# Reassigning the PSUM banks of the hidden and output stages in the closing update MLP, with the waits that go with them

A Trainium2 kernel in raw Bass, reviewed for correctness before it was run.

## The reference

~~~python
import numpy as np
import jax
import jax.numpy as jnp
def _softmax(x, axis=-1):
    return jax.nn.softmax(x, axis=axis)
def _gelu(x):
    return jax.nn.gelu(x, approximate=True)
def _silu(x):
    return jax.nn.silu(x)
def _sigmoid(x):
    return jax.nn.sigmoid(x)
def _layernorm(x, axis=-1, eps=1e-05):
    m = jnp.mean(x, axis=axis, keepdims=True)
    v = jnp.var(x, axis=axis, keepdims=True)
    return (x - m) / jnp.sqrt(v + eps)
def _scatter_add(tgt, idx, src, axis=0):
    return tgt.at[idx].add(src)
def _segment_sum(src, seg, n):
    return jax.ops.segment_sum(src, seg, n)
kernel_name = 'mk_gnn_resnorm_d2_gnn_r32_e14e48'
def setup_inputs(seed: int=0):
    np.random.seed(seed)
    _w = jnp.asarray
    def _rec_inputs():
        import jax
        import jax.numpy as jnp
        _gk = jax.random.key(seed)
        x = -0.0005121 + 1.001 * jax.random.normal(jax.random.fold_in(_gk, 1), (3125, 64), jnp.float32)
        src = jax.random.randint(jax.random.fold_in(_gk, 2), (100000,), 0, 3125, jnp.int32)
        dst = jnp.minimum((3125 * jax.random.uniform(jax.random.fold_in(_gk, 3), (100000,)) ** 2.0).astype(jnp.int32), 99999)
        _o = jnp.argsort(dst, stable=True)
        src = src[_o]
        dst = dst[_o]
        edge_attr_3 = 0.000669165 + 0.999965 * jax.random.normal(jax.random.fold_in(_gk, 11), (100000, 3), jnp.float32)
        edge_weight1 = jax.random.uniform(jax.random.fold_in(_gk, 13), (100000, 1), jnp.float32, 0.0, 9.99999)
        return (x, src, dst, edge_attr_3, edge_weight1)
    x, src, dst, edge_attr_3, edge_weight1 = _rec_inputs()
    def _L0_gnn_setup():
        import jax, jax.numpy as jnp
        import numpy as np
        N, E, L, HEADS, HID = (50000, 18750, 4, 8, 128)
        IN_C, OUT_C = (64, 64)
        D_HEAD = HID // HEADS
        def _layer_norm(x, g, b, eps=1e-05):
            m = jnp.mean(x, axis=-1, keepdims=True)
            v = jnp.mean((x - m) ** 2, axis=-1, keepdims=True)
            return (x - m) * jax.lax.rsqrt(v + eps) * g + b
        def _transformer_conv(h, src, dst, Wq, bq, Wk, bk, Wv, bv, Ws, bs, Wbeta):
            n, f = h.shape
            q = (h @ Wq.T + bq)[dst].reshape(-1, HEADS, D_HEAD)
            k = (h @ Wk.T + bk)[src].reshape(-1, HEADS, D_HEAD)
            v = (h @ Wv.T + bv)[src].reshape(-1, HEADS, D_HEAD)
            alpha = jnp.sum(q * k, axis=-1) / float(np.sqrt(D_HEAD))
            amax = jax.ops.segment_max(alpha, dst, num_segments=n)
            ex = jnp.exp(alpha - amax[dst])
            denom = jax.ops.segment_sum(ex, dst, num_segments=n)
            a = ex / (denom[dst] + 1e-16)
            out = jax.ops.segment_sum((a[:, :, None] * v).reshape(-1, f), dst, num_segments=n)
            x_r = h @ Ws.T + bs
            beta = jax.nn.sigmoid(jnp.concatenate([out, x_r, out - x_r], axis=-1) @ Wbeta.T)
            return beta * x_r + (1.0 - beta) * out
        def _forward(x, src, dst, Wi, bi, Wq, bq, Wk, bk, Wv, bv, Ws, bs, Wbeta, ln_g, ln_b, W1, b1, W2, b2, Wo, bo):
            h = jax.nn.gelu(x @ Wi.T + bi, approximate=False)
            for i in range(L):
                res = h
                h = _transformer_conv(h, src, dst, Wq[i], bq[i], Wk[i], bk[i], Wv[i], bv[i], Ws[i], bs[i], Wbeta[i])
                h = _layer_norm(h + res, ln_g[i], ln_b[i])
                res = h
                f = jax.nn.gelu(h @ W1[i].T + b1[i], approximate=False) @ W2[i].T + b2[i]
                h = f + res
            return h @ Wo.T + bo
        key = jax.random.key(seed)
        ks = jax.random.split(key, 24)
        rn = lambda k, shp, s=0.05: jax.random.normal(k, shp, jnp.float32) * s
        x = jax.random.normal(ks[0], (N, IN_C), jnp.float32)
        edge_index = jax.random.randint(ks[1], (2, E), 0, N, dtype=jnp.int64)
        return {'x': x, 'edge_index': edge_index, 'Wi': rn(ks[2], (HID, IN_C)), 'bi': jnp.zeros((HID,), jnp.float32), 'Wq': rn(ks[3], (L, HID, HID)), 'bq': jnp.zeros((L, HID), jnp.float32), 'Wk': rn(ks[4], (L, HID, HID)), 'bk': jnp.zeros((L, HID), jnp.float32), 'Wv': rn(ks[5], (L, HID, HID)), 'bv': jnp.zeros((L, HID), jnp.float32), 'Ws': rn(ks[6], (L, HID, HID)), 'bs': jnp.zeros((L, HID), jnp.float32), 'Wbeta': rn(ks[7], (L, 1, 3 * HID)), 'ln_g': jnp.ones((L, HID), jnp.float32), 'ln_b': jnp.zeros((L, HID), jnp.float32), 'W1': rn(ks[8], (L, 4 * HID, HID)), 'b1': jnp.zeros((L, 4 * HID), jnp.float32), 'W2': rn(ks[9], (L, HID, 4 * HID)), 'b2': jnp.zeros((L, HID), jnp.float32), 'Wo': rn(ks[10], (OUT_C, HID)), 'bo': jnp.zeros((OUT_C,), jnp.float32)}
    _L0_gnn_all = _L0_gnn_setup()
    _L0_gnn_in = {k: v for k, v in _L0_gnn_all.items() if k in ('Wi', 'bi', 'Wq', 'bq', 'Wk', 'bk', 'Wv', 'bv', 'Ws', 'bs', 'Wbeta', 'ln_g', 'ln_b', 'W1', 'b1', 'W2', 'b2', 'Wo', 'bo')}
    del _L0_gnn_all
    def _L1_gnn_setup():
        import jax, jax.numpy as jnp
        import numpy as np
        N, E, DIN, DOUT, NB = (50000, 25000, 64, 64, 16)
        MAX_RADIUS = 10.0
        key = jax.random.key(seed)
        ks = jax.random.split(key, 16)
        x = jax.random.normal(ks[0], (N, DIN), dtype=jnp.float32)
        edge_index = jax.random.randint(ks[1], (2, E), 0, N, dtype=jnp.int64)
        edge_vec = jax.random.normal(ks[2], (E, 3), dtype=jnp.float32)
        edge_len = jax.random.uniform(ks[3], (E, 1), dtype=jnp.float32) * MAX_RADIUS
        def lin(k, fan_in, fan_out):
            b = 1.0 / np.sqrt(fan_in)
            kw, kb = jax.random.split(k)
            W = jax.random.uniform(kw, (fan_in, fan_out), minval=-b, maxval=b, dtype=jnp.float32)
            bias = jax.random.uniform(kb, (fan_out,), minval=-b, maxval=b, dtype=jnp.float32)
            return (W, bias)
        mw1, mb1 = lin(ks[4], 2 * DIN + NB, 2 * DOUT)
        mw2, mb2 = lin(ks[5], 2 * DOUT, DOUT)
        uw1, ub1 = lin(ks[6], DIN + DOUT, DOUT)
        uw2, ub2 = lin(ks[7], DOUT, DOUT)
        ln_g = jnp.ones((DOUT,), dtype=jnp.float32)
        ln_b = jnp.zeros((DOUT,), dtype=jnp.float32)
        return {'x': x, 'edge_index': edge_index, 'edge_vec': edge_vec, 'edge_len': edge_len, 'mw1': mw1, 'mb1': mb1, 'mw2': mw2, 'mb2': mb2, 'uw1': uw1, 'ub1': ub1, 'uw2': uw2, 'ub2': ub2, 'ln_g': ln_g, 'ln_b': ln_b}
    _L1_gnn_all = _L1_gnn_setup()
    _L1_gnn_in = {k: v for k, v in _L1_gnn_all.items() if k in ('mw1', 'mb1', 'mw2', 'mb2', 'uw1', 'ub1', 'uw2', 'ub2', 'ln_g', 'ln_b')}
    del _L1_gnn_all
    return {'x': x, 'src': src, 'dst': dst, 'edge_attr_3': edge_attr_3, 'edge_weight1': edge_weight1, 'L0_gnn_Wi': _L0_gnn_in['Wi'], 'L0_gnn_bi': _L0_gnn_in['bi'], 'L0_gnn_Wq': _L0_gnn_in['Wq'], 'L0_gnn_bq': _L0_gnn_in['bq'], 'L0_gnn_Wk': _L0_gnn_in['Wk'], 'L0_gnn_bk': _L0_gnn_in['bk'], 'L0_gnn_Wv': _L0_gnn_in['Wv'], 'L0_gnn_bv': _L0_gnn_in['bv'], 'L0_gnn_Ws': _L0_gnn_in['Ws'], 'L0_gnn_bs': _L0_gnn_in['bs'], 'L0_gnn_Wbeta': _L0_gnn_in['Wbeta'], 'L0_gnn_ln_g': _L0_gnn_in['ln_g'], 'L0_gnn_ln_b': _L0_gnn_in['ln_b'], 'L0_gnn_W1': _L0_gnn_in['W1'], 'L0_gnn_b1': _L0_gnn_in['b1'], 'L0_gnn_W2': _L0_gnn_in['W2'], 'L0_gnn_b2': _L0_gnn_in['b2'], 'L0_gnn_Wo': _L0_gnn_in['Wo'], 'L0_gnn_bo': _L0_gnn_in['bo'], 'L1_gnn_mw1': _L1_gnn_in['mw1'], 'L1_gnn_mb1': _L1_gnn_in['mb1'], 'L1_gnn_mw2': _L1_gnn_in['mw2'], 'L1_gnn_mb2': _L1_gnn_in['mb2'], 'L1_gnn_uw1': _L1_gnn_in['uw1'], 'L1_gnn_ub1': _L1_gnn_in['ub1'], 'L1_gnn_uw2': _L1_gnn_in['uw2'], 'L1_gnn_ub2': _L1_gnn_in['ub2'], 'L1_gnn_ln_g': _L1_gnn_in['ln_g'], 'L1_gnn_ln_b': _L1_gnn_in['ln_b']}
def reference(x, src, dst, edge_attr_3, edge_weight1, L0_gnn_Wi, L0_gnn_bi, L0_gnn_Wq, L0_gnn_bq, L0_gnn_Wk, L0_gnn_bk, L0_gnn_Wv, L0_gnn_bv, L0_gnn_Ws, L0_gnn_bs, L0_gnn_Wbeta, L0_gnn_ln_g, L0_gnn_ln_b, L0_gnn_W1, L0_gnn_b1, L0_gnn_W2, L0_gnn_b2, L0_gnn_Wo, L0_gnn_bo, L1_gnn_mw1, L1_gnn_mb1, L1_gnn_mw2, L1_gnn_mb2, L1_gnn_uw1, L1_gnn_ub1, L1_gnn_uw2, L1_gnn_ub2, L1_gnn_ln_g, L1_gnn_ln_b):
    import jax
    import jax.numpy as jnp
    def _L0_gnn_ref(x, edge_index, Wi, bi, Wq, bq, Wk, bk, Wv, bv, Ws, bs, Wbeta, ln_g, ln_b, W1, b1, W2, b2, Wo, bo):
        import jax, jax.numpy as jnp
        import numpy as np
        N, E, L, HEADS, HID = (50000, 18750, 4, 8, 128)
        IN_C, OUT_C = (64, 64)
        D_HEAD = HID // HEADS
        def _layer_norm(x, g, b, eps=1e-05):
            m = jnp.mean(x, axis=-1, keepdims=True)
            v = jnp.mean((x - m) ** 2, axis=-1, keepdims=True)
            return (x - m) * jax.lax.rsqrt(v + eps) * g + b
        def _transformer_conv(h, src, dst, Wq, bq, Wk, bk, Wv, bv, Ws, bs, Wbeta):
            n, f = h.shape
            q = (h @ Wq.T + bq)[dst].reshape(-1, HEADS, D_HEAD)
            k = (h @ Wk.T + bk)[src].reshape(-1, HEADS, D_HEAD)
            v = (h @ Wv.T + bv)[src].reshape(-1, HEADS, D_HEAD)
            alpha = jnp.sum(q * k, axis=-1) / float(np.sqrt(D_HEAD))
            amax = jax.ops.segment_max(alpha, dst, num_segments=n)
            ex = jnp.exp(alpha - amax[dst])
            denom = jax.ops.segment_sum(ex, dst, num_segments=n)
            a = ex / (denom[dst] + 1e-16)
            out = jax.ops.segment_sum((a[:, :, None] * v).reshape(-1, f), dst, num_segments=n)
            x_r = h @ Ws.T + bs
            beta = jax.nn.sigmoid(jnp.concatenate([out, x_r, out - x_r], axis=-1) @ Wbeta.T)
            return beta * x_r + (1.0 - beta) * out
        def _forward(x, src, dst, Wi, bi, Wq, bq, Wk, bk, Wv, bv, Ws, bs, Wbeta, ln_g, ln_b, W1, b1, W2, b2, Wo, bo):
            h = jax.nn.gelu(x @ Wi.T + bi, approximate=False)
            for i in range(L):
                res = h
                h = _transformer_conv(h, src, dst, Wq[i], bq[i], Wk[i], bk[i], Wv[i], bv[i], Ws[i], bs[i], Wbeta[i])
                h = _layer_norm(h + res, ln_g[i], ln_b[i])
                res = h
                f = jax.nn.gelu(h @ W1[i].T + b1[i], approximate=False) @ W2[i].T + b2[i]
                h = f + res
            return h @ Wo.T + bo
        src, dst = (edge_index[0], edge_index[1])
        return _forward(x, src, dst, Wi, bi, Wq, bq, Wk, bk, Wv, bv, Ws, bs, Wbeta, ln_g, ln_b, W1, b1, W2, b2, Wo, bo)
    def _L1_gnn_ref(x, edge_index, edge_vec, edge_len, mw1, mb1, mw2, mb2, uw1, ub1, uw2, ub2, ln_g, ln_b):
        import jax, jax.numpy as jnp
        import numpy as np
        N, E, DIN, DOUT, NB = (50000, 25000, 64, 64, 16)
        MAX_RADIUS = 10.0
        src, dst = (edge_index[0], edge_index[1])
        dist = edge_len[:, 0]
        centers = jnp.linspace(0.0, MAX_RADIUS, NB)
        width = (centers[1] - centers[0]) * 0.5
        rbf = jnp.exp(-(dist[:, None] - centers) ** 2 / (2.0 * width ** 2))
        msg_in = jnp.concatenate([x[src], x[dst], rbf], axis=-1)
        msg = jax.nn.silu(msg_in @ mw1 + mb1) @ mw2 + mb2
        agg = jax.ops.segment_sum(msg, dst, num_segments=x.shape[0])
        cnt = jax.ops.segment_sum(jnp.ones((dst.shape[0],), dtype=x.dtype), dst, num_segments=x.shape[0])
        agg = agg / jnp.maximum(cnt, 1.0)[:, None]
        upd_in = jnp.concatenate([x, agg], axis=-1)
        out = jax.nn.silu(upd_in @ uw1 + ub1) @ uw2 + ub2
        mu = out.mean(-1, keepdims=True)
        var = ((out - mu) ** 2).mean(-1, keepdims=True)
        out = (out - mu) * jax.lax.rsqrt(var + 1e-05) * ln_g + ln_b
        return out
    edge_index = jnp.stack([src, dst])
    x = _layernorm(x + _L0_gnn_ref(x, edge_index, L0_gnn_Wi, L0_gnn_bi, L0_gnn_Wq, L0_gnn_bq, L0_gnn_Wk, L0_gnn_bk, L0_gnn_Wv, L0_gnn_bv, L0_gnn_Ws, L0_gnn_bs, L0_gnn_Wbeta, L0_gnn_ln_g, L0_gnn_ln_b, L0_gnn_W1, L0_gnn_b1, L0_gnn_W2, L0_gnn_b2, L0_gnn_Wo, L0_gnn_bo), axis=-1)
    x = _layernorm(x + _L1_gnn_ref(x, edge_index, edge_attr_3, edge_weight1, L1_gnn_mw1, L1_gnn_mb1, L1_gnn_mw2, L1_gnn_mb2, L1_gnn_uw1, L1_gnn_ub1, L1_gnn_uw2, L1_gnn_ub2, L1_gnn_ln_g, L1_gnn_ln_b), axis=-1)
    return x
_drawn_inputs = setup_inputs
def setup_inputs(seed=0):
    import zlib
    import numpy as np
    out = dict(_drawn_inputs(seed))
    spreads = {'L0_gnn_bi': (0.0, 0.1),
     'L0_gnn_bq': (0.0, 0.8),
     'L0_gnn_bk': (0.0, 0.8),
     'L0_gnn_bv': (0.0, 0.1),
     'L0_gnn_bs': (0.0, 0.1),
     'L0_gnn_ln_g': (1.0, 0.2),
     'L0_gnn_ln_b': (0.0, 0.1),
     'L0_gnn_b1': (0.0, 0.1),
     'L0_gnn_b2': (0.0, 0.1),
     'L0_gnn_bo': (0.0, 0.1),
     'L1_gnn_ln_g': (1.0, 0.2),
     'L1_gnn_ln_b': (0.0, 0.1)}
    factors = {'edge_weight1': 8.0, 'L0_gnn_Wq': 2.845, 'L0_gnn_Wk': 2.912, 'L1_gnn_mb1': 5.833}
    for name, (base, spread) in spreads.items():
        noise = np.random.default_rng([zlib.crc32(name.encode()), seed]).standard_normal(out[name].shape)
        drawn = base * np.exp(spread * noise) if base else spread * noise
        out[name] = jnp.asarray(drawn.astype(out[name].dtype))
    for name, factor in factors.items():
        out[name] = (out[name] * factor).astype(out[name].dtype)
    return out
~~~

## The kernel before

This version failed with a data race:

~~~text
PsumBankConflict: PSUM bank conflict (core 0): Activation READ(bank1) and the earlier PE WRITE(bank1) both use PSUM bank 1, partitions 0-31, and nothing orders them: the earlier instruction is PE instruction #12615 and engine Activation is only synchronized with PE instructions through #12610. Two engines may not access one 2048-byte PSUM bank within the same 32-partition quadrant at the same time, reads included and whether or not their bytes overlap (here partitions 0-127 on PE and 0-127 on Activation): the bank is one single-ported RAM per partition and the hardware does not arbitrate. On trn2 the NEFF runs to completion and NRT reports TRAINIUM_NC_ERROR_TYPE_PSUM_COLLISION (NRT_EXEC_COMPLETED_WITH_ERR, code 1004), a colliding read can return corrupted data and a colliding Activation or DVE write is mostly dropped; measured for every pairing of a PE write, an Activation read or write and a DVE read or write in one block, clean across quadrants and across banks. Order the two with a semaphore wait, or put them on different banks. (neuron-cc's scheduler fences such pairs, in a pass concourse does not run; Tile serializes the accesses to each PSUM bank.)
Prior Instruction I-14996 :  PE Matmult out=[dt.float32@bank1_set+384:[[512, 128], [1, 64]]] in=[dt.float32@u_2_set:[[64, 65], [1, 64]], dt.float32@slots_set+13512:[[16896, 65], [1, 128]]] start_tensor_calc=True stop_tensor_calc=True tile_size=(128, 128) tile_position=(0, 0)  update:S[y_ps]++1
[cut]
~~~

Parts that the change does not touch are left out, as marked.

~~~python
from contextlib import ExitStack
import numpy as np
import concourse.bass as bass
from concourse import mybir
F32 = mybir.dt.float32
BF16 = mybir.dt.bfloat16
I32 = mybir.dt.int32
ALU = mybir.AluOpType
ACT = mybir.ActivationFunctionType
X = mybir.AxisListType.X
P = 128
N = 3125
E = 100000
L = 4
HEADS, DH = 8, 16
HID = HEADS * DH
NB = -(-N // P)
NPAD = NB * P
TILES = -(-E // P) + 2
PLACES = -(-E // P) + NB - 1
CH = 16
RING = 4
CHUNKS = -(-PLACES // CH)
V = CHUNKS * CH
VC = -(-V // P)
FULL, REM = CHUNKS // RING, CHUNKS % RING
G = 4
NG = CH // G
VW = DH + 1
KVW = HID + HEADS * VW
BW = 5
NI = NB // BW
NT = -(-NB // 4)
GW = BW * P
GA = BW * HEADS * VW
HALF = GW // 2
BIG = 1.0e30
RW = P + 4
SPAN = TILES
HEAD = 512
NEAR = RING
ROUNDS = 4
LAST_PLACES = PLACES - (CHUNKS - 1) * CH
LAST_NG = -(-LAST_PLACES // G)
START = (RING - 1) * NG + 1
NBASIS = 16
STACK = P // NBASIS
QS, BAND = 2 * HID, KVW
VEC0_W = 3 * HID
VEC1 = {"bo": 0, "mb1": 64, "mb2": 192, "ub1": 256, "ub2": 320, "g": 384, "b": 448}
VEC1_W = 512
XW = 65
FIN_W = P + 64 + XW + 1
ASKED = ((0, 0), (1, 0), (2, 0), (3, 0), (0, 1), (1, 1), (4, 0), (2, 1), (3, 1), (4, 1))
PARTS = ((0, 3), (3, 6), (6, 9), (9, 12), (12, 14), (14, 16))
WITHIN = [m for m, (_, end) in enumerate(PARTS) if end % G]
LAST_PARTS = [m for m, (first, _) in enumerate(PARTS) if first < LAST_PLACES]
LAST_HALVES = -(-LAST_PLACES // (CH // 2))
assert PARTS[LAST_PARTS[-1]][1] == LAST_PLACES and len(LAST_PARTS) > 1
assert LAST_HALVES == 1 and LAST_PARTS[0] in WITHIN and LAST_NG > 1
assert NB % BW == 0 and REM > 1 and FULL % ROUNDS == 0
def build_program(nc, a, out):
    with ExitStack() as ctx:
        def sb(name, shape, dt=F32):
            return ctx.enter_context(nc.sbuf_tensor(name, shape, dt))
        def sem(name):
            return ctx.enter_context(nc.semaphore(name))
        def sems(name, n):
            return [sem(f"{name}{k}") for k in range(n)]
        bank = [ctx.enter_context(nc.psum_tensor(f"bank{k}", [P, 512], F32)) for k in range(8)]
        kv_table = nc.dram_tensor("kv_table", [NPAD, KVW], F32, kind="Internal").ap()
        src_table = nc.dram_tensor("src_table", [NPAD, HID], F32, kind="Internal").ap()
        flat_dst = nc.dram_tensor("flat_dst", [VC * P * P + P], F32, kind="Internal").ap()
        flat_rst = nc.dram_tensor("flat_rst", [2, CH, VC * HEADS, RW], BF16, kind="Internal").ap()
        flat_len = nc.dram_tensor("flat_len", [VC * P * P], F32, kind="Internal").ap()
        flat_rel = nc.dram_tensor("flat_rel", [3, VC * P * P], BF16, kind="Internal").ap()
        ident = sb("ident", [P, P])
        eps = sb("eps", [P, BW])
        half_power = sb("half_power", [P, BW])
        guarded = sb("guarded", [P, BW])
        count = bank[4][:, 3 * P:4 * P]
        iota = sb("iota", [P, P])
        place = sb("place", [P, VC])
        centers = sb("centers", [P, 1])
        miss = sb("miss", [P, 1])
        spread = sb("spread", [3 * NG, NG, P], BF16)
        terms = sb("terms", [3 * NG, RING, G * P], BF16)
# ... lines 88 to 129 left out
        b_in = sb("b_in", [1, 2, HEADS, CH + 1])
        fb_out = sb("fb_out", [1, 2 * HEADS * (CH + 1) + 2])
        f_out, b_out = [fb_out[:, i * HEADS * (CH + 1):(i + 1) * HEADS * (CH + 1)].rearrange("p (h t) -> p h t", h=HEADS) for i in range(2)]
        c_out = fb_out[:, :].rearrange("p (a x) -> p a x", a=2)[:, :, 0:HEADS * (CH + 1)].rearrange("p a (h t) -> p a h t", h=HEADS)[:, :, :, 0:CH]
        c_row = sb("c_row", [1, 2, P])
        icol = sb("icol", [P, 2])
        gap = sb("gap", [1, HEADS])
        shift = sb("shift", [P, HEADS])
        scale = sb("scale", [P, HEADS])
        late = resets[:, :, :, :].rearrange("p a c e -> p (a c e)").bitcast(F32)
        rbf = late[:, 0:2 * CH // STACK * P].rearrange("p (a j e) -> p a j e", a=2, e=P)
        m_1c = late[:, 2 * CH // STACK * P:2 * CH // STACK * P + STACK * HID].rearrange("p (q k) -> p q k", q=STACK)
        at = [0]
        def node_tile(width):
            s = at[0]
            at[0] += width
            assert at[0] <= RING * CH * KVW
            return flat_slots[:, s:s + width]
        def rows_of(n, width=P):
            return node_tile(n * width).rearrange("p (b k) -> p b k", b=n)
        tsrc, t1, t2, dx = [rows_of(BW) for _ in range(4)]
        zT = [node_tile(GW) for _ in range(2)]
        assert at[0] <= CH * KVW
        kvst = rows_of(NB, KVW)
        assert at[0] >= (2 * CH + LAST_PLACES) * KVW
        g1 = [node_tile(4 * GW).rearrange("p (f k) -> p f k", f=4) for _ in range(2)][::-1]
        oh_f = oh[:, :, :, :].rearrange("p a c k -> p (a c k)")
        spare = rows_of(BW)
        o_c = [rows_of(BW), *[oh_f[:, CH // 2 * P + i * GW:CH // 2 * P + (i + 1) * GW].rearrange("p (b k) -> p b k", b=BW)
                              for i in range(NI - 1)]]
        waste_sq = o_c[0][:, :, 0:64]
        mean_of, var_of, inv_of = [[oh_f[:, 2 * GW + (m * 2 * NI + n) * BW:2 * GW + (m * 2 * NI + n + 1) * BW]
                                            for n in range(2 * NI)] for m in range(3)]
        fin = w_1[0:64, 0:FIN_W]
        m_2T, u_1b, mb2_rows, ub1_col = fin[:, 0:P], fin[:, P:P + 64], fin[:, P + 64:P + 64 + XW], fin[:, FIN_W - 1:FIN_W]
        m_2u = w_1[:, 3 * P:3 * P + 64]
        mean = [tsrc, t1, t2, dx, g1[1][:, 3, :].rearrange("p (b k) -> p b k", b=BW)]
        meanT = [zT[0], zT[1], *[g1[1][:, f, :] for f in range(3)]]
        hidden = [*[g1[0][0:XW, f, :] for f in range(4)], spare[0:XW, :, :].rearrange("p b k -> p (b k)")]
        y_ps_of = [bank[(1, 5)[i % 2]][:, P:P + BW * 64].rearrange("p (b k) -> p b k", b=BW) for i in range(NI)]
        y_rows = [kvst[:, i * BW:(i + 1) * BW, 0:64] for i in range(NI)]
        out_rows = [kvst[:, i * BW:(i + 1) * BW, 64:P] for i in range(NI)]
        den = rows_of(BW, HEADS)
        w02, w12 = sb("w02", [P, P]), sb("w12", [P, P])
        logit = sb("logit", [P, 3, NB])
        beta = sb("beta", [P, NB])
        waste = oh[:, 1, 0:BW, :]
        st = [sb(f"st{k}", [P, BW]) for k in range(7)]
        su_f = flat_slots[:, 0:TILES]
        su_i = flat_slots[:, TILES:2 * TILES].bitcast(I32)
        su_o = flat_slots[:, 2 * TILES:3 * TILES]
        row = flat_slots[:, 10500:10500 + 12 * (NB + 1)].rearrange("p (a b) -> p a b", a=12)
        rowi = flat_slots[:, 10900:10900 + 4 * (NB + 1)].bitcast(I32).rearrange("p (a b) -> p a b", a=4)
        vt = flat_slots[:, 11100:11100 + 4 * VC].rearrange("p (a b) -> p a b", a=4)
        vti = sb("vti", [P, VC], I32)
        flat_qs = qs[:, :, :].rearrange("p b k -> p (b k)")
        row_sets = flat_qs[:, 0:3 * VC * P].bitcast(I32).rearrange("p (c x) -> p c x", c=VC)
        rows_i, rows_d, rows_l = [row_sets[:, :, m * P:(m + 1) * P] for m in range(3)]
        rows_f = flat_qs[:, 3 * VC * P:4 * VC * P].rearrange("p (c e) -> p c e", c=VC)
        r_dst = oh_f[:, 0:VC * P].rearrange("p (c e) -> p c e", c=VC)
        r_rel = oh_f[:, 900:900 + VC * P].rearrange("p (c e) -> p c e", c=VC)
        r_ok = oh_f[:, 1800:1800 + VC * P].rearrange("p (c e) -> p c e", c=VC)
        r_prev = oh_f[:, 2700:2700 + VC * P].rearrange("p (c e) -> p c e", c=VC)
        all_ones = flat_slots[:, 11900:11900 + P]
        w_i = flat_slots[0:64, 11700:11700 + HID]
        r_next = r_ok
        r_words = flat_slots[:, 13000:13000 + VC * RW].rearrange("p (i c e) -> p i c e", i=2, c=VC)
        r_bf = flat_slots[:, 13000:13000 + VC * RW].bitcast(BF16).rearrange("p (i c e) -> p i c e", i=2, c=VC)
        below, chosen, diagonal = [flat_slots[:, 12030 + m * 30:12030 + m * 30 + NB + 1] for m in range(3)]
        full_rows, tail_count, head_count, total = [flat_slots[0:NB + 1, 12120 + m:12121 + m] for m in range(4)]
        limit_row, limit = flat_slots[:, 12130:12130 + NB + 1], flat_slots[:, 12160:12161]
        first_dst = flat_slots[:, 12161:12162]
        r_src = flat_slots[:, 15000:15000 + VC * P].rearrange("p (c e) -> p c e", c=VC)
        spread_f = flat_slots[0:3 * NG, 14000:14000 + NG * P].rearrange("p (j e) -> p j e", j=NG)
        r_terms = flat_slots[:, 11300:11300 + 3 * VC * P // 2].bitcast(BF16).rearrange("p (f c e) -> p f c e", f=3, c=VC)
        r_near = flat_qs[:, 4 * VC * P:5 * VC * P].rearrange("p (c e) -> p c e", c=VC)
        r_sq = flat_qs[:, 5 * VC * P:6 * VC * P].rearrange("p (c e) -> p c e", c=VC)
        edge_word = flat_slots[0:1, 11200:11202]
        ld_const, ld_count, ld_rows, ld_layer, ld_dst = sem("ld_const"), sem("ld_count"), sem("ld_rows"), sem("ld_layer"), sem("ld_dst")
# ... lines 209 to 284 left out
        def _(sp):
# ... lines 286 to 395 left out
            for i in range(NI - 1):
                sp.wait_ge(out_ready, START + i + 1)
                sp.dma_start(out[i * GW:(i + 1) * GW, :].rearrange("(b p) k -> p b k", p=P), out_rows[i]).then_inc(out_sent, 16)
            sp.wait_ge(out_ready, START + NI)
            full = (N // P) % BW
# ... lines 401 to 405 left out
        def _(pool):
# ... lines 407 to 447 left out
            def root(sums, out, nth):
# ... lines 449 to 451 left out
                pool.tensor_tensor(out, guarded[:, :], half_power[:, :], ALU.pow).then_inc(var_ans, 1)
            pool.wait_ge(acc_done, START + CH * (L * CHUNKS + CHUNKS - 3))
            for i in range(NI):
                pool.memset(hidden[i][64:XW, :], 1.0).then_inc(hid_one, 1)
            for nth, (i, m) in enumerate(ASKED):
                pool.wait_ge(var_ready, START + nth + 1)
                root(var_of[2 * i + m], inv_of[2 * i + m], nth)
        @block.scalar
        def _(act):
            def turned_onehots(g, j, groups=NG):
                act.wait_ge(sq_spread, START + NG * g + j + 1)
                act.wait_ge(q_spread, START + NG * g + max(j - 1, 0))
                act.activation(ohT[:, j % 2, :, :].rearrange("p a b -> p (a b)"), bank[j % 2][:, :], ACT.Relu,
                               bias=miss[:, 0:1], scale=-1.0).then_inc(ohT_made, counts_for(j, groups))
            def onehots(l, g, k, prior, halves):
                act.wait_ge(acc_done, START + CH * (l * CHUNKS + prior))
                for half in range(halves):
                    skipped = 2 - halves if half == halves - 1 else 0
                    for t in range(half * CH // 2, (half + 1) * CH // 2):
                        act.activation(oh[:, k % 2, t, :], iota[:, :], ACT.Abs, bias=rel_e[:, bass.ds((prior + 1) * CH + t, 1)],
                                       scale=-1.0).then_inc(oh_far, 1 + (skipped * CH // 2 if t == (half + 1) * CH // 2 - 1 else 0))
                    tiles = oh[:, k % 2, half * CH // 2:(half + 1) * CH // 2, :]
                    act.wait_ge(oh_far, START + CH * (l * (CHUNKS - 1) + prior) + (half + 1) * CH // 2)
                    act.activation(tiles, tiles, ACT.Relu, bias=1.0, scale=-1.0).then_inc(oh_made, 1 + skipped)
            def attend_step(l, i, k, ahead):
                g = l * CHUNKS + RING * i + k
# ... lines 478 to 508 left out
            def distances(nth, c, k):
                act.wait_ge(len_in[k % 2], 16 * nth)
                act.activation(rbf[:, k % 2, :, :], rbf[:, k % 2, :, :], ACT.Square, bias=centers[:, 0:1]).then_inc(sq_done, 1)
            def basis(c, k):
                act.wait_ge(sq_done, START + c + 1)
# ... lines 514 to 529 left out
            def silu(g, k, j, groups):
                act.wait_ge(spread_used, START + NG * g + j + 1)
                s = slots[:, k, j * G:(j + 1) * G, HID:2 * HID]
                act.activation(s, s, ACT.Silu).then_inc(silu_done, counts_for(j, groups))
            def deviation(out, width, sums=st[5]):
                return act.activation(out[:, :], sums[:, :], ACT.Sqrt, bias=eps[:, 0:1], scale=1.0 / width)
            def start_rows():
                act.wait_ge(ld_rows, 48)
                for m in range(2 * NI):
                    act.wait_ge(in_ps, START + m + 1)
                    act.activation(hT[m // 2][:, m % 2 * HALF:(m % 2 + 1) * HALF], bank[2 + m % 2][:, 0:HALF], ACT.Gelu,
                                   bias=b_i[:, 0:1]).then_inc(in_act, 1)
            def keep_rows(l):
                for n in range(NT):
# ... lines 544 to 556 left out
            def normed(l, i):
                r = NI * l + i
                act.wait_ge(h_new, START + 2 * NI * l + 2 * max(i - 1, 0))
                act.wait_ge(t_ps, START + r + 1)
                act.activation(zT[i % 2][:, 0:4 * P], bank[0][:, :], ACT.Identity, bias=cols[:, 5:6],
# ... lines 562 to 564 left out
            def feed(l, i):
                for k in range(8):
                    f, s = k // 2, k % 2
                    act.wait_ge(ffn_ps, START + 8 * (NI * l + i) + k + 1)
                    act.activation(g1[i % 2][:, f, s * HALF:(s + 1) * HALF], bank[k % 4][:, 0:HALF], ACT.Gelu,
                                   bias=cols[:, f:f + 1]).then_inc(ffn_act, 1)
            def turned_x(i):
                act.wait_ge(x_ps, START + i + 1)
                act.copy(xT_flag[:, i * GW:i * GW + 4 * P], bank[0][0:XW, :]).then_inc(x_out, 1)
                act.copy(xT_flag[:, i * GW + 4 * P:(i + 1) * GW], bank[1][0:XW, 0:P]).then_inc(x_out, 1)
            def sources(i):
                act.wait_ge(src_ps, START + i + 1)
# ... lines 577 to 597 left out
                gate(l, 2)
                gate(l, 3)
                for i in range(2, NI):
                    if last:
                        x_deviations(i - 2)
                    deviations(l, i)
                    if i == NI - 2:
                        gate(l, NI - 1)
                    normed(l, i)
                    feed(l, i)
                    if last:
                        turned_x(i - 2)
                        sources(i - 2)
                if last:
                    for i in (NI - 2, NI - 1):
                        x_deviations(i)
                        turned_x(i)
                        sources(i)
            start_rows()
            act.wait_ge(ld_const, 16 * 10)
            with act.Fori(0, L - 1) as l:
                layer(l, False)
            layer(L - 1, True)
            load_lengths(0, 0)
            distances(1, 0, 0)
            basis(0, 0)
            turned_onehots(L * CHUNKS, 0)
            turned_onehots(L * CHUNKS, 1)
            with act.Fori(0, FULL) as i:
                for k in range(RING):
                    message_step(i, k, True)
            for k in range(REM - 2):
                message_step(FULL, k, True)
            def means_turned(i):
                act.wait_ge(mean_ps, START + i + 1)
                act.copy(meanT[i][:, 0:4 * P], bank[0][:, :]).then_inc(mean_out, 1)
                act.copy(meanT[i][:, 4 * P:GW], bank[1][:, 0:P]).then_inc(mean_out, 1)
            def activated(i):
                act.wait_ge(hid_ps, START + i + 1)
                act.activation(hidden[i][0:64, 0:4 * P], bank[4 - i % 2 * 2][0:64, :], ACT.Silu, bias=ub1_col).then_inc(hid_act, 1)
                act.activation(hidden[i][0:64, 4 * P:GW], bank[5 - i % 2 * 2][0:64, 0:P], ACT.Silu, bias=ub1_col).then_inc(hid_act, 1)
            def squares(i, m):
                n = 2 * i + m
                if m == 0:
                    act.wait_ge(y_ps, START + i + 1)
                else:
                    act.wait_ge(y_mid, START + i + 1)
                for b in range(BW):
                    ins = act.activation(waste_sq[:, b, :], y_rows[i][:, b, :] if m else y_ps_of[i][:, b, :], ACT.Square, scale=0.125,
                                         accum_out=var_of[n][:, b:b + 1])
                ins.then_inc(var_ready, 1)
            C = CHUNKS - 2
            load_lengths(C + 1, REM - 1)
            for j in range(2):
                silu(L * CHUNKS + C, REM - 2, j, NG)
                turned_onehots(L * CHUNKS + C, j + 2)
            distances(RING // 2 * FULL + (REM - 1) // 2 + 1, C + 1, REM - 1)
            basis(C + 1, REM - 1)
            for j in range(2):
                turned_onehots(L * CHUNKS + C + 1, j, LAST_NG)
            for j in range(2, NG):
                silu(L * CHUNKS + C, REM - 2, j, NG)
            means_turned(0)
            silu(L * CHUNKS + C + 1, REM - 1, 0, LAST_NG)
            activated(0)
            silu(L * CHUNKS + C + 1, REM - 1, 1, LAST_NG)
            means_turned(1)
            squares(0, 0)
            for i in range(1, NI - 1):
                activated(i)
                means_turned(i + 1)
                squares(i, 0)
            squares(0, 1)
            activated(NI - 1)
            squares(1, 1)
            squares(NI - 1, 0)
            for i in range(2, NI):
                squares(i, 1)
        @block.tensor
        def _(pe):
            def spread_terms(g, turn, k, j, groups=NG):
                pe.wait_ge(terms_in[k], 16 * (turn + 1))
                pe.wait_ge(ohT_made, START + NG * g + max(j - 1, 0))
                pe.matmul(bank[j % 2][:, :], spread[:, j, :], terms[:, k, :], start=True, stop=True)\
                    .then_inc(sq_spread, counts_for(j, groups))
            def rows(g, k, j, blocks, basis=None, groups=NG):
                pe.wait_ge(ohT_made, START + NG * g + j + 1)
                pe.wait_ge(spread_used, START + NG * g + max(j - 1, 0))
                for t in range(G):
                    o = bank[2 + j % 2][:, t * P:(t + 1) * P]
# ... lines 688 to 694 left out
            def add_up(g, k, j, width, done, base, last=False):
# ... lines 696 to 698 left out
                for t in range(j * G, min((j + 1) * G, PARTS[parts[-1]][1])):
                    part = next(m for m in parts if PARTS[m][0] <= t < PARTS[m][1])
                    first, end = PARTS[part]
                    if t == first:
                        pe.wait_ge(acc_done, START + CH * g + (PARTS[part - 2][1] if part > 1 else PARTS[part - 2][1] - CH))
                    o = (t - first) * HEADS * VW
                    mm = pe.matmul(bank[6 + part % 2][:, o:o + width], oh[:, k % 2, t, :], slots[:, k, t, HID:HID + width],
# ... lines 706 to 708 left out
                    elif t == end - 1:
                        mm.then_inc(part_ps, len(WITHIN) if last else 1)
            def keep_busy(times):
                for _ in range(times):
# ... lines 713 to 814 left out
            def start_rows():
                for m in range(2 * NI):
                    pe.wait_ge(in_act, START + max(m - 1, 0))
                    pe.matmul(bank[2 + m % 2][:, 0:HALF], w_i[:, :], xT[:, m * HALF:(m + 1) * HALF],
                              start=True, stop=True).then_inc(in_ps, 1)
            def keys(l, i):
                pe.wait_ge(ld_kv, 32 * (l + 1))
                for b in range(BW):
                    m = BW * i + b
                    pe.wait_ge(a_ev, START + NB * l + max(m - 1, 0))
                    pe.matmul(bank[4 + m % 2 * 3][:, 0:BAND], hT[i][:, b * P:(b + 1) * P], w_kv[:, :], start=True, stop=True).then_inc(a_ps, 1)
            def queries(l):
                pe.wait_ge(ld_q, 32 * (l + 1))
                pe.wait_ge(a_ev, START + NB * (l + 1))
                for b in range(NB):
                    pe.wait_ge(q_ev, START + NB * l + max(b - 1, 0))
                    rows_b = hT[b // BW][:, b % BW * P:(b % BW + 1) * P]
                    pe.matmul(bank[6 + b % 2][:, 0:QS], rows_b, w_qs[:, :], start=True, stop=True).then_inc(s_ps, 1)
                    n = b // 4
                    if b % 4 == 0:
                        pe.wait_ge(h_ev, START + NT * l + max(n - 1, 0))
                    mm = pe.transpose(bank[n % 2][:, b % 4 * P:(b % 4 + 1) * P], rows_b, ident[:, :])
                    if b % 4 == 3 or b == NB - 1:
# ... lines 838 to 847 left out
            def expand(l, i):
                r = NI * l + i
                pe.wait_ge(t_out, START + 2 * r + 2)
                for k in range(8):
                    f, s = k // 2, k % 2
                    pe.wait_ge(ffn_act, START + 8 * NI * l + max(8 * i + k - 3, 0))
                    pe.matmul(bank[k % 4][:, 0:HALF], w_1[:, f * HID:(f + 1) * HID],
                              zT[i % 2][:, s * HALF:(s + 1) * HALF], start=True, stop=True).then_inc(ffn_ps, 1)
            def contract(l, i, between=None):
                r = NI * l + i
                for s in range(2):
                    pe.wait_ge(h_new, START + 2 * r)
                    if i == 0 and s == 1:
                        pe.wait_ge(acc_done, START + CH * CHUNKS * (l + 1))
                    for f in range(4):
                        pe.wait_ge(ffn_act, START + 8 * r + 2 * f + s + 1)
# ... lines 864 to 868 left out
            def outputs(i):
                pe.wait_ge(h_new, START + 2 * NI * (L - 1) + 2 * i + 2)
                pe.wait_ge(pair_q, START + 2 * max(i - 1, 0))
                for b in range(BW):
                    mm = pe.matmul(bank[4][:, b * 64:(b + 1) * 64], hT[i][:, b * P:(b + 1) * P], w_o[:, :],
                                   start=True, stop=True)
                mm.then_inc(wo_ps, 1)
            def turn_x(i):
                pe.wait_ge(x_new, START + i + 1)
                pe.wait_ge(t_out, START + 2 * NI * (L - 1) + 2 * min(i + 3, NI))
                pe.wait_ge(pair_s, START + 2 * i)
                pe.wait_ge(ffn_act, START + 8 * NI * (L - 1) + min(8 * (i + 2) + 6, 8 * NI))
                for b in range(BW):
                    mm = pe.transpose(bank[b // 4][0:XW, (b % 4) * P:(b % 4 + 1) * P], xn[:, i * BW + b, :], ident[:, :])
                mm.then_inc(x_ps, 1)
            def pairs(i):
# ... lines 885 to 889 left out
                pe.wait_ge(pair_q, START + 2 * i)
                pe.wait_ge(wo_ev, START + min(i + 2, NI))
                for b in range(BW):
                    mm = pe.matmul(bank[7 if b < 4 else 4][:, b % 4 * P:(b % 4 + 1) * P], xT[:, (i * BW + b) * P:(i * BW + b + 1) * P],
# ... lines 894 to 930 left out
            LAST = L - 1
            start_rows()
            pe.wait_ge(su_idx, 1)
            for c in range(VC):
                mm = pe.transpose(bank[5 if c < 4 else 0][0:1, c % 4 * P:(c % 4 + 1) * P], vt[:, 3, c:c + 1], ident[:, :])
            mm.then_inc(su_blk, 1)
            for i in range(NI):
                pe.wait_ge(in_act, START + 2 * i + 2)
                keys(0, i)
            for n, rows_x in enumerate([r_src, r_rel]):
                pe.wait_ge(su_turn, n + 1)
                for c in range(VC):
                    k = n * VC + c
                    if k >= 2:
                        pe.wait_ge(su_taken, k - 1)
                    pe.transpose(bank[2 + k % 2][:, 0:P], rows_x[:, c, :], ident[:, :]).then_inc(su_turned, 1)
            pe.wait_ge(su_taken, 2 * VC)
            pe.wait_ge(su_blocks, 1)
            pe.wait_ge(ld_const, 16 * 10)
            with pe.Fori(0, LAST) as l:
                layer(l, False)
            layer(LAST, True)
            blocks = block_numbers(0)
            pe.wait_ge(ld_basis, 32)
            pe.matmul(bank[5][:, 0:64], m_2T, u_1b, start=True, stop=True)
            pe.matmul(bank[5][0:XW, 64:P], mb2_rows, u_1b, start=True, stop=True).then_inc(composed, 1)
            pe.wait_ge(rbf_done, START + 1)
            front(L * CHUNKS, turn_of(L, 0, 0), 0, blocks, 0)
            with pe.Fori(0, FULL) as i:
                for k in range(RING):
                    message_step(i, k, True)
            for k in range(REM - 2):
                message_step(FULL, k, True)
            def turn_means(i):
                pe.wait_ge(mean_ready, START + i + 1)
                pe.wait_ge(mean_out, START + 2 * i)
                for b in range(BW):
                    mm = pe.transpose(bank[b // 4][:, b % 4 * P:(b % 4 + 1) * P], mean[i][:, b, :], ident[:, :])
                mm.then_inc(mean_ps, 1)
            def span(i, part):
                return slice(i * GW + 4 * P, (i + 1) * GW) if part else slice(i * GW, i * GW + 4 * P)
            def hidden_ps(i, part):
                return bank[4 + part - i % 2 * 2][0:64, 0:(BW - 4) * P if part else 4 * P]
            def hide_x(i):
                pe.wait_ge(hid_act, START + 2 * max(i - 1, 0))
                for part in range(2):
                    pe.matmul(hidden_ps(i, part), u_1[:, :], xT_flag[:, span(i, part)], start=True, stop=False)
            def hide_mean(i):
                pe.wait_ge(mean_out, START + 2 * i + 2)
                for part in range(2):
                    mm = pe.matmul(hidden_ps(i, part), m_2u, meanT[i][:, span(0, part)], start=False, stop=True)
                mm.then_inc(hid_ps, 1)
            def emit(i):
                pe.wait_ge(hid_act, START + 2 * i + 2)
                pe.wait_ge(y_ev, START + max(i - 1, 0))
                for b in range(BW):
                    mm = pe.matmul(y_ps_of[i][:, b, :], hidden[i][:, b * P:(b + 1) * P], u_2[:, :],
                                   start=True, stop=True)
                mm.then_inc(y_ps, 1)
            C = CHUNKS - 2
            g = L * CHUNKS + C + 1
            blocks = block_numbers(C + 1)
            for j in range(2):
                spread_terms(g, turn_of(L, FULL, REM - 1), REM - 1, j, LAST_NG)
            add_up(g - 1, REM - 2, 0, HID + 1, silu_done, C)
            add_up(g - 1, REM - 2, 1, HID + 1, silu_done, C)
            pe.wait_ge(rbf_done, START + C + 2)
            rows(g, REM - 1, 0, blocks, C + 1, LAST_NG)
            add_up(g - 1, REM - 2, 2, HID + 1, silu_done, C)
            rows(g, REM - 1, 1, blocks, C + 1, LAST_NG)
            add_up(g - 1, REM - 2, 3, HID + 1, silu_done, C)
            pe.wait_ge(composed_kept, START + 1)
            turn_means(0)
            hide_x(0)
            hide_mean(0)
            add_up(g, REM - 1, 0, HID + 1, silu_done, C + 1, True)
            turn_means(1)
            pe.wait_ge(hid_one, NI)
            emit(0)
            add_up(g, REM - 1, 1, HID + 1, silu_done, C + 1, True)
            hide_x(1)
            hide_mean(1)
            for i in range(2, NI):
                turn_means(i)
# ... lines 1015 to 1019 left out
        def _(dve):
# ... lines 1021 to 1083 left out
            def onehots(g, k, c, half, halves=2):
                H = CH // 2
                dve.tensor_tensor(oh[:, k % 2, half * H:(half + 1) * H, :], bc(count[:, :], H),
                                  bcl(rel_e[:, bass.ds(c * CH + half * H, H)], P), ALU.is_equal)\
                    .then_inc(oh_made, 2 - half if half == halves - 1 else 1)
            def add_place(g, l, i, k, t, blocks, width):
                part = next(m for m in range(len(PARTS)) if PARTS[m][0] <= t < PARTS[m][1])
# ... lines 1091 to 1095 left out
                elif t == first:
                    dve.wait_ge(part_ps, START + len(WITHIN) * g + WITHIN.index(part) + 1)
                dve.wait_ge(acc_done, START + CH * g + t)
                a_t, o = acc[:, blocks[t], 0:width], (t - first) * HEADS * VW
                dve.tensor_tensor(a_t, a_t, bank[6 + part % 2][:, o:o + width], ALU.add)\
                    .then_inc(acc_done, CH - t if last and t == LAST_PLACES - 1 else 1)
            def add_part(g, l, i, k, part, blocks, width):
                for t in range(*PARTS[part]):
                    add_place(g, l, i, k, t, blocks, width)
# ... lines 1105 to 1118 left out
            def first_scans(g, c):
# ... lines 1120 to 1122 left out
                aT = bank[4][:, 0:P]
                dve.tensor_tensor_scan(fwd[:, :], rst[:, c, :], aT, -BIG, op0=ALU.add, op1=ALU.max).then_inc(fwd_one, 1)
                dve.wait_ge(rcol_done, START + g + 1)
                dve.tensor_tensor_scan(bwd[:, ::-1], rst_b[:, c, :], aT[:, ::-1], -BIG, op0=ALU.add, op1=ALU.max)\
                    .then_inc(bwd_one, 1)
                dve.tensor_copy(f_in[:, 0, :, 0:1], f_out[:, :, CH:CH + 1]).then_inc(carry_set, 1)
            def carries(g, c):
# ... lines 1130 to 1138 left out
                dve.tensor_tensor_scan(b_out[:, :, :].rearrange("p h t -> p (h t)")[:, ::-1],
                                       b_in[:, 1, :, :].rearrange("p h t -> p (h t)")[:, ::-1],
                                       b_in[:, 0, :, :].rearrange("p h t -> p (h t)")[:, ::-1], -BIG,
                                       op0=ALU.add, op1=ALU.max).then_inc(b_done, 1)
                dve.wait_ge(f_done, START + g + 1)
                dve.wait_ge(b_done, START + g + 1)
# ... lines 1145 to 1150 left out
            def attend_step(l, i, k, ahead, step=None):
# ... lines 1152 to 1158 left out
                dve.wait_ge(cols_copied, START + g + 1)
                dve.tensor_tensor_scan(fwd[:, :], R, aT, icol[:, 0:1], op0=ALU.add, op1=ALU.max).then_inc(fwd_two, 1)
                dve.wait_ge(bwd_one, START + g + 1)
                dve.tensor_tensor_scan(bwd[:, ::-1], Rb, aT[:, ::-1], icol[:, 1:2], op0=ALU.add, op1=ALU.max)\
                    .then_inc(bwd_two, 1)
                dve.wait_ge(fwd_two, START + g + 1)
                dve.wait_ge(bwd_two, START + g + 1)
                dve.tensor_tensor(fwd[:, :], fwd[:, :], bwd[:, :], ALU.max).then_inc(max_done, 1)
                dve.wait_ge(max_done, START + g + 1)
                dve.tensor_tensor(bwd[:, :], aT, fwd[:, :], ALU.subtract).then_inc(arg_done, 1)
                dve.wait_ge(scale_done, START + g + 1)
                dve.wait_ge(acc_done, START + CH * g)
                a_0 = acc[:, blocks[0], :].rearrange("p (h k) -> p h k", h=HEADS)
                dve.tensor_tensor(a_0, a_0, bcl(scale[:, :], VW), ALU.mult).then_inc(acc_scaled, 1)
# ... lines 1173 to 1236 left out
            def message_step(i, k, ahead):
# ... lines 1238 to 1241 left out
                blocks = block_numbers(c)
                def add(part):
                    add_part(g, L, i, k, part, blocks, HID + 1)
                add(0)
# ... lines 1246 to 1357 left out
            def destinations(i):
                bias = vec1[:, VEC1["mb1"]:VEC1["mb1"] + HID]
                dve.wait_ge(dst_ps, START + i + 1)
                dve.tensor_tensor(qs[:, i * BW:i * BW + 4, 0:HID], bank[7][:, :].rearrange("p (b k) -> p b k", b=4),
                                  bc(bias, 4), ALU.add).then_inc(pair_q, 1)
                dve.tensor_tensor(qs[:, i * BW + 4, 0:HID], bank[4][:, 0:HID], bias, ALU.add).then_inc(pair_q, 1)
            def finish_group(l, i, step, last):
                if not last:
                    projected_keys(l + 1, i)
                    return
                dve.wait_ge(sums_ready, START + NI * l + min(i + 3, NI))
                new_x(i, step)
                if i > 0:
                    destinations(i - 1)
            def layer(l, last):
# ... lines 1373 to 1379 left out
                for k in range(REM):
                    attend_step(l, FULL, k, k < REM - 1, step)
                dve.wait_ge(acc_done, START + CH * CHUNKS * (l + 1))
                if last:
                    dve.tensor_scalar(xn[:, :, 64], acc[:, :, DH], 0.5, None, ALU.is_ge)
# ... lines 1385 to 1402 left out
            K_BEGIN = 1 + NI
            K_LAYER, K_LAST = 1 + 10 * NI, 6 * NI
# ... lines 1405 to 1480 left out
            C = CHUNKS - 2
            g = L * CHUNKS + C
            def take_mean(i, added):
                assert (CHUNKS - 2) * CH + added >= min((i + 1) * BW + TILES - 3, PLACES)
                dve.wait_ge(acc_done, START + CH * g + added)
                step(dve.tensor_scalar(logit[:, 0, group(i)], acc[:, group(i), HID], 1.0, None, ALU.max))
                step(dve.reciprocal(beta[:, group(i)], logit[:, 0, group(i)]))
# ... lines 1488 to 1533 left out
RBF_WIDTH = (10.0 / (NBASIS - 1)) * 0.5
RBF_SCALE = -1.0 / (2.0 * RBF_WIDTH ** 2)
def lay_out(inp):
# ... lines 1537 to 1547 left out
    T = lambda w: w.transpose(0, 2, 1)
# ... lines 1549 to 1565 left out
    a["fin"] = np.concatenate([m["mw2"].T, m["uw1"][64:128], np.tile(m["mb2"][:, None], (1, XW)), m["ub1"][:, None]], 1)
# ... lines 1567 to 1571 left out
    a["iota"] = np.tile(np.arange(P, dtype=np.float32), (P, 1))
# ... lines 1573 to 1580 left out
    a["centers"] = np.tile(-np.linspace(0.0, 10.0, NBASIS, dtype=np.float32), STACK)[:, None]
    return {k: np.ascontiguousarray(v) for k, v in a.items()}
def kernel(**inputs):
# ... lines 1584 to 1588 left out
    aps = {k: nc.dram_tensor(f"in_{k}", v.shape, mybir.dt.from_np(v.dtype), kind="ExternalInput").ap() for k, v in laid.items()}
    out = nc.dram_tensor("out_0", (N, 64), F32, kind="ExternalOutput").ap()
# ... lines 1591 to 1594 left out
~~~

## The change

The closing stage of the second GNN layer overlaps the last message chunk with the update MLP, so mean transposes, hidden products and output products share eight PSUM banks with the message pipeline. The change gives the output product `y_ps_of` banks 2 and 3, away from the mean transposes in banks 0 and 1. It places the hidden products by a table, `HIDDEN = (4, 4, 6, 4, 6)`, so that they use banks 4 and 5, or 6 and 7. `hide_x` now waits for the group that last held its pair of banks. Before the first use of banks 6 and 7 it also waits for the last aggregation add.

~~~diff
--- before.py
+++ after.py
@@ -44,8 +44,9 @@
 LAST_NG = -(-LAST_PLACES // G)
 START = (RING - 1) * NG + 1
 NBASIS = 16
 STACK = P // NBASIS
+HIDDEN = (4, 4, 6, 4, 6)
 QS, BAND = 2 * HID, KVW
 VEC0_W = 3 * HID
 VEC1 = {"bo": 0, "mb1": 64, "mb2": 192, "ub1": 256, "ub2": 320, "g": 384, "b": 448}
 VEC1_W = 512
@@ -165,9 +166,9 @@
         m_2u = w_1[:, 3 * P:3 * P + 64]
         mean = [tsrc, t1, t2, dx, g1[1][:, 3, :].rearrange("p (b k) -> p b k", b=BW)]
         meanT = [zT[0], zT[1], *[g1[1][:, f, :] for f in range(3)]]
         hidden = [*[g1[0][0:XW, f, :] for f in range(4)], spare[0:XW, :, :].rearrange("p b k -> p (b k)")]
-        y_ps_of = [bank[(1, 5)[i % 2]][:, P:P + BW * 64].rearrange("p (b k) -> p b k", b=BW) for i in range(NI)]
+        y_ps_of = [bank[2 + i % 2][:, 0:BW * 64].rearrange("p (b k) -> p b k", b=BW) for i in range(NI)]
         y_rows = [kvst[:, i * BW:(i + 1) * BW, 0:64] for i in range(NI)]
         out_rows = [kvst[:, i * BW:(i + 1) * BW, 64:P] for i in range(NI)]
         den = rows_of(BW, HEADS)
         w02, w12 = sb("w02", [P, P]), sb("w12", [P, P])
@@ -633,10 +634,10 @@
                 act.copy(meanT[i][:, 0:4 * P], bank[0][:, :]).then_inc(mean_out, 1)
                 act.copy(meanT[i][:, 4 * P:GW], bank[1][:, 0:P]).then_inc(mean_out, 1)
             def activated(i):
                 act.wait_ge(hid_ps, START + i + 1)
-                act.activation(hidden[i][0:64, 0:4 * P], bank[4 - i % 2 * 2][0:64, :], ACT.Silu, bias=ub1_col).then_inc(hid_act, 1)
-                act.activation(hidden[i][0:64, 4 * P:GW], bank[5 - i % 2 * 2][0:64, 0:P], ACT.Silu, bias=ub1_col).then_inc(hid_act, 1)
+                act.activation(hidden[i][0:64, 0:4 * P], bank[HIDDEN[i]][0:64, :], ACT.Silu, bias=ub1_col).then_inc(hid_act, 1)
+                act.activation(hidden[i][0:64, 4 * P:GW], bank[HIDDEN[i] + 1][0:64, 0:P], ACT.Silu, bias=ub1_col).then_inc(hid_act, 1)
             def squares(i, m):
                 n = 2 * i + m
                 if m == 0:
                     act.wait_ge(y_ps, START + i + 1)
@@ -969,11 +970,13 @@
                 mm.then_inc(mean_ps, 1)
             def span(i, part):
                 return slice(i * GW + 4 * P, (i + 1) * GW) if part else slice(i * GW, i * GW + 4 * P)
             def hidden_ps(i, part):
-                return bank[4 + part - i % 2 * 2][0:64, 0:(BW - 4) * P if part else 4 * P]
+                return bank[HIDDEN[i] + part][0:64, 0:(BW - 4) * P if part else 4 * P]
             def hide_x(i):
-                pe.wait_ge(hid_act, START + 2 * max(i - 1, 0))
+                pe.wait_ge(hid_act, START + 2 * max(i - 1, min(i, 1)))
+                if i == 2:
+                    pe.wait_ge(acc_done, START + CH * CHUNKS * (L + 1))
                 for part in range(2):
                     pe.matmul(hidden_ps(i, part), u_1[:, :], xT_flag[:, span(i, part)], start=True, stop=False)
             def hide_mean(i):
                 pe.wait_ge(mean_out, START + 2 * i + 2)
~~~

## The check

The check is the build for the chip, then a run in the instruction-level simulator with its race detector on. The run must end, and the outputs must be finite and agree with the reference within bounds. The ways it can end:

A. it passes
B. a data race: two accesses to the same memory (SBUF, PSUM or DRAM) that nothing orders, a PSUM bank conflict among them
C. a semaphore race: a wait that different increments can meet, or an increment or clear that is not ordered with a wait and can change what the wait sees
D. deadlock or hang: instructions wait on each other for ever, whether the build finds the cycle, the simulator stops, or the run times out
E. NaN or inf turns up in an output or on the way
F. wrong values: finite, but they differ from the reference by more than the check allows
G. a read of memory that was never written or still holds another tile's data, or an access out of bounds
H. the build refuses the kernel: no space, an operand or instruction that the hardware rules do not allow, or a check of the builder such as low-precision accumulation
I. the chip stops the program with an error

## The review, before the run

Constants: NB = 25, NI = 5, PLACES = 806, CHUNKS = 51, LAST_PLACES = 6, LAST_NG = 2. The earlier race was `emit(0)` writing bank 1 while `means_turned(1)` read it. Everything after that point is unproven by the earlier run. The Trainium skill's PSUM page makes the unit of conflict bank × quadrant, reads included, so each bank is traced whole.

**Banks 0 and 1.** The last message users are the two `spread_terms` calls. ACT reads them in `turned_onehots(L * CHUNKS + C + 1, j, LAST_NG)`. `rows(g, REM - 1, 0/1)` waits for `ohT_made` before PE reaches `turn_means(0)`. Later turns wait `mean_out >= START + 2 * i`, so both copies of group i-1 are done. No `y_ps` remains here, which closes the reported conflict.

**Banks 2 and 3, new home of `y_ps`.** `rows` writes them for the last chunk, j = 0 and j = 1. Their reader signals `spread_used`, `silu` waits for that, and `add_up` waits for `silu_done`.
- `emit(0)` (bank 2) follows `add_up(g, REM - 1, 0, ...)`, so the j = 0 read is over.
- `emit(1)` (bank 3) needs `activated(1)`, so it falls after `hide_mean(1)` and hence after `add_up(g, REM - 1, 1, ...)`.
- Reuse: `emit(2)`, `emit(3)` and `emit(4)` wait `y_ev >= START + 1, 2, 3`, which are the releases of y 0, 1, 2 on the same bank.
- Size: 5 × 64 = 320 columns fit in 512.

ACT reads `y_ps_of[i]` in `squares(i, 0)` and DVE reads it too. That pair needs DVE to follow `var_ans`. `root` takes `var_of` straight from ACT and `ASKED` matches ACT's order of `squares`, so this is the natural chain, but the DVE lines are not shown.

**Banks 4 and 5, hidden 0, 1, 3.**
- `hide_x(0)` is unchanged. It writes over `count` and the composed weights. PE waits for `composed_kept`, and the earlier run passed this point.
- `hide_x(1)` waits START + 2·max(0, 1) = START + 2, both activations of group 0.
- `hide_x(3)` waits START + 4, group 1.

Each matches the previous tenant.

**Banks 6 and 7, hidden 2 and 4.** The previous writers are `add_up` parts 0 and 1 of the last chunk; the reader is `add_place` on DVE. `hide_x(2)` waits `acc_done >= START + CH * CHUNKS * (L + 1)` = 13 + 4080 = 4093. The last chunk gives five increments of 1 and one of `CH - t` = 11, a total of 16, so the value is reached exactly after the last read. `hide_x(4)` waits START + 6, which is `activated(2)`.

**Progress.** The final adds need `add_up(g, REM - 1, 1, ..., True)`, which PE issues before `hide_x(1)`. `take_mean(3)` and `take_mean(4)` also need last-chunk adds (at least 1 and 6 of them), so a sensible DVE order runs those adds early. A hang would need DVE to wait, before the adds, on something that comes after `hide_x(2)`, or the unseen `last` to be false in this pass. `hide_x(3)` and `hide_x(4)` wait on activations that ACT issues before the `means_turned` that PE already required.

**Accumulation.** Each `hide_x`/`hide_mean` pair opens one group per bank. No other start lands in that bank before the matching stop. The `emit` products are single start/stop groups at disjoint columns.

**SBUF.** `hidden`, `meanT` and `mean` are distinct per group. `kvst` ends at 10440, past the last chunk's used slots at 10032. `hid_one` covers the ones rows. None of these moved.

**Consistency and numerics.** Both `hidden_ps` and `activated` index `HIDDEN`. `y_ps_of` is one shared list. The arithmetic is unchanged.

The place to trust least is the unseen DVE tail: when it reads `y_ps_of` relative to ACT's squares, and where it puts the last adds relative to the y work. Nothing visible contradicts the needed order.

Chances: A 0.75, B 0.12, C 0.01, D 0.05, E 0.01, F 0.03, G 0.01, H 0.01, I 0.01.

Forecast: A.

## The result

The version failed with a data race.

~~~text
RaceCondition: Single-core race (core 0)
WRITE(slots) without proper synchronization with prior op WRITE(slots) which is Activation instruction #6286, but this WRITE is only synchronized with Activation instructions through #6283.
Prior Instruction I-8546 : ACT Activation wait:S[y_ps]>=17 out=[dt.float32@slots_set+16200:[[16896, 128], [1, 64]], dt.float32@oh_set+1360:[[4096, 128], [1, 1]]] in=[dt.float32@bank3_set:[[512, 128], [1, 64]], 0, 0.125, 0] func=ActivationFunctionType.Square 
Current Instruction I-8552 : ACT Activation wait:S[y_mid]>=14 out=[dt.float32@slots_set+16200:[[16896, 128], [1, 64]], dt.float32@oh_set+1335:[[4096, 128], [1, 1]]] in=[dt.float32@slots_set+3840:[[16896, 128], [1, 64]], 0, 0.125, 0] func=ActivationFunctionType.Square 
~~~

## The repair

A later version passed the same check. Against the failing version:

~~~diff
--- before.py
+++ after.py
@@ -637,18 +637,19 @@
                 act.wait_ge(hid_ps, START + i + 1)
                 act.activation(hidden[i][0:64, 0:4 * P], bank[HIDDEN[i]][0:64, :], ACT.Silu, bias=ub1_col).then_inc(hid_act, 1)
                 act.activation(hidden[i][0:64, 4 * P:GW], bank[HIDDEN[i] + 1][0:64, 0:P], ACT.Silu, bias=ub1_col).then_inc(hid_act, 1)
             def squares(i, m):
                 n = 2 * i + m
                 if m == 0:
                     act.wait_ge(y_ps, START + i + 1)
                 else:
                     act.wait_ge(y_mid, START + i + 1)
+                act.wait_ge(var_ready, START + ASKED.index((i, m)))
                 for b in range(BW):
                     ins = act.activation(waste_sq[:, b, :], y_rows[i][:, b, :] if m else y_ps_of[i][:, b, :], ACT.Square, scale=0.125,
                                          accum_out=var_of[n][:, b:b + 1])
                 ins.then_inc(var_ready, 1)
             C = CHUNKS - 2
             load_lengths(C + 1, REM - 1)
             for j in range(2):
                 silu(L * CHUNKS + C, REM - 2, j, NG)
                 turned_onehots(L * CHUNKS + C, j + 2)
~~~

## Why

The fault is a write-after-write on one scratch tile by one engine. `squares` dumps the full Square result into `waste_sq[:, b, :]`, where `waste_sq = o_c[0][:, :, 0:64]`. That address depends on `b` alone, so all ten calls write the same five slices. Of the two outputs, only the `accum_out` column differs from call to call.

The two instructions can be identified from the printed operands.
- `START` is 13. The prior one waits `S[y_ps]>=17`, which is START + i + 1 with i = 3 and m = 0. It reads bank 3, which is `y_ps_of[3]`.
- Its accumulator column is oh+1360. `var_of[n]` starts at 1280 + (10 + n)·5 = 1330 + 5n, so n = 6, which is `squares(3, 0)`.
- The current one waits `S[y_mid]>=14`, so i = 0 and m = 1. Column 1335 gives n = 1, which is `squares(0, 1)`. Its input at slots+3840 is the start of `kvst`, hence `y_rows[0]`.
- The output of both is slots+16200. The allocations sum to 2560 + 1280 + 6600 + 5120 + 640 = 16200, the start of `o_c[0]`, so both are the b = 0 slice.

ACT issues `squares(0, 0)`, then the loop over i = 1, 2, 3, then `squares(0, 1)`. Inside the loop the `y_ps` wait orders the scratch by accident. `emit(i)` needs `hid_act >= START + 2 * i + 2`, which includes `activated(i)`. ACT issues that after `squares(i - 1, 0)`. Observing it therefore covers the previous use of the scratch.

At `squares(0, 1)` that chain ends. Its only wait is `y_mid` for group 0, raised in lines left out, and by the tool's account this brings no later ACT progress. The best ACT knowledge is still the one gained from `y_ps >= 17`, namely the second activation of `activated(3)`. Counting back from #6286 over the two copies of `means_turned(4)` gives #6283, the number in the message.

The diff under review changes neither `waste_sq`, nor the waits and main output of `squares`, nor the order of ACT's calls. The overlap was probably latent in the earlier version, hidden by its earlier failure; no run shows that separately.

The repair adds `act.wait_ge(var_ready, START + ASKED.index((i, m)))` before the five activations. `ASKED` lists the calls in ACT's own issue order, and each call raises `var_ready` once, on its last activation. For (0, 1) the index is 4 and the wait is 17, the value reached when `squares(3, 0)` ends. Every call now waits for all earlier calls. Above the base `START`, ACT waits only on its own earlier increments, so the line cannot deadlock.

It gives a real completion order, so it removes the overlap and does not merely hide it from the checker. It also covers later neighbours such as `squares(0, 1)` and `squares(1, 1)`, for which the printed lines show no ordering either. Whether those would have been reported alone is not run.

The repair changes no bank assignment. `HIDDEN`, the new `y_ps_of` and the `hide_x` waits stand as they were in the version that passed, and have nothing to do with this message.

## On a chip

Harm to the output is unlikely: the raced bytes are a discarded Square result, and no printed line reads `waste_sq`, while the wanted sums go to separate `accum_out` columns. This rests on the code and on the Trainium skill's PSUM page, which calls ScalarE's queue strict FIFO. Nothing shown measures two unsynchronised ScalarE writes to the same SBUF bytes.

## The review in hindsight

The step that went wrong is the SBUF paragraph: "`hidden`, `meanT` and `mean` are distinct per group. [...] None of these moved." It listed some SBUF tiles of the tail and stopped, leaving out `waste_sq`, which is written by every group and is not distinct per group. It also leaned on "None of these moved". Yet its first paragraph had said that everything after the old failure was unproven, so unchanged lines there deserved the same tracing as changed ones.

The ordering of ACT's outputs was asked about against other engines, not against ACT's own earlier writes. `squares` was examined for `y_ps_of` and `var_of`, never for its main output operand. The definition `waste_sq = o_c[0][:, :, 0:64]` has no index for `i` or `m`. The ACT tail places `squares(0, 1)` directly after `squares(3, 0)`, with only a `y_mid` wait between them. Asking what proves to ACT that the earlier call has finished would have found nothing in the printed lines.

The place it trusted least, the DVE tail, was not where the run failed. Its bank tracing agrees with the outcome: the repaired version passed with the same bank assignments and `hide_x` waits, plus the added `var_ready` wait.

## What to carry to other kernels

List throwaway outputs among the buffers: a scratch tile given to an accumulating instruction is written like any other, and two uses on one engine still need a completion order in this checker. Where an unrelated wait happens to order such a tile, find the first call at which that wait changes to another semaphore. When the previous version stopped early, trace the unchanged code past the stop as closely as the changed code.
